# A change to a kernel

A Trainium2 kernel in raw Bass. Each change is traced through the code before it is run; then its result is given, and at the end why.

## The inputs

From the reference program:

~~~python
kernel_name = 'mk_xattn_ffn_d1_seqx_r8_9e84fe'
~~~

The reference program's inputs, by name, type and shape:

~~~text
x: float32 [4, 256, 256]
ctx_1024: float32 [4, 256, 128]
L0_xattn_Wq: float32 [256, 2048]
L0_xattn_Wk: float32 [128, 2048]
L0_xattn_Wv: float32 [128, 2048]
L0_xattn_Wo: float32 [2048, 256]
L0_xattn_gq: float32 [128]
L0_xattn_gk: float32 [128]
L0_ffn_W_fc: float32 [1024, 256]
L0_ffn_W_proj: float32 [256, 1024]
~~~

## The kernel

This version passes the check below. Parts that the changes do not touch are left out, as marked.

~~~python
import math
import concourse.bass as bass
from concourse import mybir
from contextlib import ExitStack
def xattn_ffn(nc, x, ctx, Wq, Wk, Wv, Wo, gq, gk, W_fc, W_proj, out):
    f32 = mybir.dt.float32
    f32r = mybir.dt.float32r
    bf16 = mybir.dt.bfloat16
    ALU = mybir.AluOpType
    ACT = mybir.ActivationFunctionType
    AX = mybir.AxisListType
    P = 128
    B, SQ, DIM = x.shape
    SKV, CD = ctx.shape[1:]
    D = gq.shape[0]
    H = Wq.shape[1] // D
    HID = W_fc.shape[0]
    GROUP = 64
    NT = B * SQ // P
    KC = DIM // P
    HT = HID // P
# ... lines 22 to 25 left out
    PAIRS = H // 2
    STEPS = B * PAIRS
    UT = 2 * KT
    NG = 2 * KC * HID // GROUP
    CHUNKS = 16
    CG = NG // CHUNKS
# ... lines 32 to 37 left out
    flat3 = "p a b -> p (a b)"
    es = ExitStack()
    with es:
        def sb(name, shape, dt=f32):
            return es.enter_context(nc.sbuf_tensor(name, shape, dt))
# ... lines 43 to 46 left out
        Wqr = [sb(f"Wqr{i}", [P, KC, 2 * D]) for i in range(2)]
        Wkr = [sb(f"Wkr{i}", [P, 2 * D]) for i in range(2)]
        Wvr = sb("Wvr", [P, H, D])
# ... lines 50 to 56 stand in the diff
        ones = sb("ones", [P, 1])
        mhalf = sb("mhalf", [P, NT])
        stats = sb("stats", [P, NT, 6])
# ... lines 60 to 63 left out
        xTh = sb("xTh", [P, B, KC, SQ], f32r)
        xTl = sb("xTl", [P, B, KC, SQ], f32r)
# ... lines 66 to 69 left out
        WvT = sb("WvT", [P, H, CD])
        WWh = sb("WWh", [P, H, DIM], f32r)
        WWl = sb("WWl", [P, H, DIM], f32r)
        wb = Wvr[:, :, :].rearrange(flat3).bitcast(bf16).rearrange("p (n k) -> p n k", k=GROUP)
        gsum = sb("gsum", [P, CG])
        gsr = [sb(f"gsr{i}", [P, CG], bf16) for i in range(2)]
        wpos = [sb(f"wpos{i}", [P, CG, GROUP], bf16) for i in range(2)]
        wneg = [sb(f"wneg{i}", [P, CG, GROUP], bf16) for i in range(2)]
        wt = Wor[:, 0:H // 2, :].rearrange(flat3).bitcast(bf16).rearrange("p (n k) -> p n k", k=GROUP)
        w1b = wt[:, 0:NG // 2, :].rearrange(flat3).rearrange("p (j d) -> p j d", j=HT)
# ... lines 80 to 89 stand in the diff
        rr = sb("rr", [P, 2 * UT])
        qn = sb("qn", [P, UT, D])
        kn = sb("kn", [P, UT, D])
# ... lines 93 to 98 left out
        rs = [sb(f"rs{u}", [P, QT]) for u in range(2)]
        Pr = [sb(f"Pr{u}", [P, QT, SKV]) for u in range(2)]
        PTh = [sb(f"PTh{u}", [P, KT, SQ], f32r) for u in range(2)]
# ... lines 102 to 107 stand in the diff
        fv = sb("fv", [P, NT])
        fr = sb("fr", [P, NT])
        yo = xn
        sTh = WWh[:, :, :].rearrange(flat3).rearrange("p (j t) -> p j t", j=HT)
        sTl = WWl[:, :, :].rearrange(flat3).rearrange("p (j t) -> p j t", j=HT)
# ... lines 113 to 115 left out
        bB = bank("bB")
        bS = [bank("bS0"), bank("bS1")]
        bT = [bank("bT0"), bank("bT1")]
        bO = bank("bO")
# ... lines 120 to 127 left out
        s_ffn = [sem("s_ffn0"), sem("s_ffn1")]
# ... lines 129 to 142 left out
        xl_done = sem("xl_done")
# ... lines 144 to 147 left out
        ww_done = sem("ww_done")
        wwh_done = sem("wwh_done")
        wwl_done = sem("wwl_done")
        t_wb = sem("t_wb")
# ... lines 152 to 159 left out
        wqh_done = sem("wqh_done")
        wql_done = sem("wql_done")
        wkh_done = sem("wkh_done")
        wkl_done = sem("wkl_done")
        q_done = sem("q_done")
        k_done = sem("k_done")
# ... lines 166 to 170 left out
        kn_done = sem("kn_done")
# ... lines 172 to 187 left out
        ol_done = [sem("ol_done0"), sem("ol_done1")]
        y_done = sem("y_done")
# ... lines 190 to 206 left out
        wv_banks = [bO, bY, bS[0], bS[1]]
        ww_banks = [bO, bY]
        wt_banks = [bA, bB, bA, bB]
# ... lines 210 to 236 stand in the diff
                hs_ = slice(m * H // 2, (m + 1) * H // 2)
                sp.dma_start(Wor[:, hs_, :], Wo.rearrange("(h p) n -> p h n", p=P)[:, hs_, :]).then_inc(s_wo[m], 16)
            sp.dma_start(xt[:, 0:QT, :], x_v[:, 0:QT, :]).then_inc(s_x[0], 16)
            load_k(0)
            sp.dma_start(ct[:, 0:KT, :], ctx_v[:, 0:KT, :]).then_inc(s_c[0], 16)
            load_q(0)
            sp.dma_start(ct[:, KT:NT, :], ctx_v[:, KT:NT, :]).then_inc(s_c[1], 16)
            load_k(1)
            load_q(1)
            sp.dma_start(Wvr[:, :, :], Wv.rearrange("p (h d) -> p h d", d=D)).then_inc(s_wv, 16)
            load_wo(0)
            load_k(2)
# ... lines 249 to 263 stand in the diff
            sp.wait_ge(s_out, 16 * NT // 2)
        @block.gpsimd
        def _(gp):
# ... lines 267 to 274 left out
            def ln_rstd(call, b, rows=1):
                s = slice(b * QT, (b + rows) * QT)
                gp.wait_ge(s_lnv, call)
# ... lines 278 to 300 stand in the diff
                gp.tensor_scalar(sse[:, :], ss[:, :], EPS * D, None, ALU.add).then_inc(sse_done, 1)
                gp.wait_ge(sse_done, n + 1)
                if n >= 1:
                    gp.wait_ge(qn_done, n)
                    gp.wait_ge(kn_done, n)
                gp.tensor_tensor(rr[:, :], sse[:, :], mhalf[:, 0:2 * UT], ALU.pow).then_inc(r_done, 1)
            def norm_p(n, u):
                gp.wait_ge(rec_done[u], n + 1)
                for t in range(QT):
                    last = gp.tensor_scalar(Pr[u][:, t, :], Pr[u][:, t, :], rs[u][:, t:t + 1], 1.0,
                                            ALU.mult, ALU.mult)
                last.then_inc(pn_done[u], 1)
            def ctx_low(b):
                gp.wait_ge(ch_done, b + 1)
                s = slice(KT * b, KT * (b + 1))
                gp.tensor_tensor(cl[:, s, :], ct[:, s, :], ch[:, s, :].bitcast(f32), ALU.subtract).then_inc(cl_done, 1)
            def ternary(c):
                p = c % 2
                gp.wait_ge(t_pn, c + 1)
                if c == 0:
                    gp.wait_ge(ww_done, PAIRS)
                gp.tensor_tensor(wpos[p][:, :, :], wpos[p][:, :, :], wneg[p][:, :, :], ALU.subtract).then_inc(t_dif, 1)
                gp.wait_ge(t_dif, c + 1)
                gp.tensor_tensor(wt[:, CG * c:CG * (c + 1), :], wpos[p][:, :, :],
                                 gsr[p][:, :].unsqueeze(2).broadcast_to([P, CG, GROUP]), ALU.mult).then_inc(t_done, 1)
# ... lines 326 to 329 left out
            split_q_lo(0)
            ctx_low(0)
            gp.wait_ge(sqk_done, 1)
            gp.tensor_scalar(sse[:, UT:2 * UT], ss[:, UT:2 * UT], EPS * D, None, ALU.add).then_inc(ssek0_done, 1)
# ... lines 334 to 337 left out
            gp.wait_ge(sqq_done, 1)
            gp.tensor_scalar(sse[:, 0:UT], ss[:, 0:UT], EPS * D, None, ALU.add).then_inc(sse_done, 1)
            gp.wait_ge(sse_done, 1)
# ... lines 341 to 367 stand in the diff
                gp.tensor_tensor(fr[:, g * T4:(g + 1) * T4], fv[:, g * T4:(g + 1) * T4], mhalf[:, 0:T4],
                                 ALU.pow).then_inc(fr_done, 1)
            for m in range(2 * HT - 1):
                g, j = divmod(m, HT)
                gp.wait_ge(h4_done, m + 1)
                if j == 0:
                    gp.tensor_scalar(ha[:, g, :], h4[m % 3], 1.0, 1.0, ALU.mult, ALU.mult).then_inc(ha_done, 1)
# ... lines 375 to 377 left out
                if m == HT + 2:
# ... lines 379 to 381 left out
        def _(act):
            act.dma_start(gqt[:, :], gq.rearrange("(p o) -> p o", o=1)).then_inc(s_g, 16)
            act.dma_start(gkt[:, :], gk.rearrange("(p o) -> p o", o=1)).then_inc(s_g, 16)
            def ctx_hi(n, src):
                act.wait_ge(ct_turned, n + 1)
                s = C_TILES[n]
                act.activation(cTh[:, s, :].rearrange(flat3), src, ACT.Copy).then_inc(cth_done, 1)
            def ctx_copy(b):
                s = slice(KT * b, KT * (b + 1))
                act.activation(ch[:, s, :], ct[:, s, :], ACT.Copy).then_inc(ch_done, 1)
            def x_hi(call):
                b, src = X_CALLS[call - 1]
                act.wait_ge(x_turned, call)
                act.activation(xTh[:, b, :, :].rearrange(flat3), src[:, :], ACT.Copy).then_inc(xh_done, 1)
            def square_k(n):
                act.wait_ge(k_done, n + 1)
                if n >= 1:
                    act.wait_ge(sse_done, n)
                for j in range(UT):
                    last = act.activation(sqj[:, UT + j, :], bB[:, j * D:(j + 1) * D], ACT.Square,
                                          accum_out=ss[:, UT + j:UT + j + 1])
                last.then_inc(sqk_done, 1)
            def square_q(n):
                act.wait_ge(q_done, n + 1)
                if n >= 1:
                    act.wait_ge(sse_done, n)
                for j in range(UT):
                    last = act.activation(sqj[:, j, :], bA[:, j * D:(j + 1) * D], ACT.Square,
                                          accum_out=ss[:, j:j + 1])
                last.then_inc(sqq_done, 1)
            def q_hi(n):
                act.wait_ge(qt_done, n + 1)
                if n >= 1:
                    act.wait_ge(s_done[1], n)
                act.activation(qh[:, :, :].rearrange(flat3), bT[0][:, :], ACT.Copy).then_inc(qh_done, 1)
            def k_hi(n):
                act.wait_ge(kt_done, n + 1)
                act.activation(kh[:, :, :].rearrange(flat3), bT[1][:, :], ACT.Copy, scale=gg[:, 0:1]).then_inc(kh_done, 1)
            def exps(n, u):
                act.wait_ge(nb_done[u], n + 1)
                if n >= 1:
                    act.wait_ge(pt_done[u], n)
                for t in range(QT):
                    last = act.activation(Pr[u][:, t, :], bS[u][:, t * SKV:(t + 1) * SKV], ACT.Exp,
                                          bias=nb[u][:, t:t + 1], scale=1.0, accum_out=su[u][:, t:t + 1])
                last.then_inc(exp_done[u], 1)
            def p_hi(n, u):
                act.wait_ge(pt_done[u], n + 1)
                if n >= 1:
                    act.wait_ge(av_done[u], n)
                act.activation(PTh[u][:, :, :].rearrange(flat3), bT[u][:, :], ACT.Copy).then_inc(pth_done[u], 1)
# ... lines 433 to 444 stand in the diff
            def ww_hi(n):
                act.wait_ge(ww_done, n + 1)
                act.activation(WWh[:, 2 * n:2 * n + 2, :].rearrange(flat3), ww_banks[n % 2][:, :],
                               ACT.Copy).then_inc(wwh_done, 1)
            def weights(n):
                act.wait_ge(w_turned, n + 1)
                act.activation((w1T[:, n, :] if n < 2 else w2T[:, 4 * (n - 2):4 * (n - 2) + 4, :].rearrange(flat3)),
                               wt_banks[n][:, :].bitcast(bf16), ACT.Copy).then_inc(wT_act, 1)
# ... lines 453 to 457 left out
            def hidden(m):
                g, j = divmod(m, HT)
# ... lines 460 to 463 left out
                elif j >= HT - 2:
                    act.wait_ge(y_done, 2 * (STEPS - HT + 1 + j))
                act.activation(sTh[:, j, :], bank_[:, :], ACT.Copy).then_inc(sh_done, 1)
                if m >= 3:
                    act.wait_ge(ha_done, m - 2)
                act.activation(h4[m % 3], bank_[:, :], ACT.Square).then_inc(h4_done, 1)
            act.wait_ge(s_const, 3)
# ... lines 471 to 477 stand in the diff
            square_k(0)
            ctx_hi(1, bS[1][:, :])
            ctx_hi(2, bS[0][:, KT * P:2 * KT * P])
            square_q(0)
# ... lines 482 to 535 stand in the diff
                if m + 2 < 2 * HT:
                    relu(m + 2)
                if m == 3:
                    x_hi(8)
        @block.tensor
        def _(pe):
# ... lines 542 to 550 left out
            def turn_x(call):
                b, dst = X_CALLS[call - 1]
                pe.wait_ge(s_xn, call)
                for c in range(KC):
                    for t in range(QT):
                        last = pe.transpose(dst[:, (QT * c + t) * P:(QT * c + t + 1) * P],
                                            xn[:, QT * b + t, c * P:(c + 1) * P], ident[:, :])
# ... lines 558 to 575 stand in the diff
                    pe.wait_ge(qn_done, n)
                for t in range(QT):
# ... lines 578 to 584 stand in the diff
                if n == 0:
                    pe.wait_ge(xl_done, 1)
                if n >= 2:
                    pe.wait_ge(ptl_done[0], n - 1)
                for t in range(QT):
                    for u in range(2):
                        last = pe.transpose(bT[0][:, u * SQ + t * P:u * SQ + (t + 1) * P], qn[:, 2 * t + u, :], ident[:, :])
                last.then_inc(qt_done, 1)
            def turn_k(n):
                pe.wait_ge(kn_done, n + 1)
                if n >= 2:
                    pe.wait_ge(ptl_done[1], n - 1)
                for t in range(KT):
                    for u in range(2):
                        last = pe.transpose(bT[1][:, u * SKV + t * P:u * SKV + (t + 1) * P], kn[:, 2 * t + u, :], ident[:, :])
                last.then_inc(kt_done, 1)
            def scores(n, u):
# ... lines 602 to 604 left out
                if n == 0:
                    pe.wait_ge(wvt_done, H // 4)
# ... lines 607 to 613 left out
            def turn_p(n, u):
                pe.wait_ge(pn_done[u], n + 1)
                ahead = min(n + 2, STEPS)
                pe.wait_ge(kl_done if u else ql_done, ahead)
                for t in range(QT):
                    for k in range(KT):
                        last = pe.transpose(bT[u][:, k * SQ + t * P:k * SQ + (t + 1) * P],
                                            Pr[u][:, t, k * P:(k + 1) * P], ident[:, :])
                last.then_inc(pt_done[u], 1)
            def attend(n, u):
                b, p = divmod(n, PAIRS)
# ... lines 625 to 627 left out
                if u == 1:
                    pe.wait_ge(ol_done[0], n + 1)
                elif n >= 1:
# ... lines 631 to 646 stand in the diff
                    pe.wait_ge(wwl_done, PAIRS)
                for t in range(QT):
                    s = slice(t * P, (t + 1) * P)
                    last = three(bY[:, t * DIM:(t + 1) * DIM], Oh[u][:, s], Ol[u][:, s],
                                 WWh[:, 2 * p + u, :], WWl[:, 2 * p + u, :],
                                 first and t == 0, False, skip_group_check=True)
                last.then_inc(y_done, 1)
# ... lines 654 to 659 left out
            def wv_wo(n):
# ... lines 661 to 670 left out
                last.then_inc(ww_done, 1)
            def turn_w(n):
                if n == 0:
                    pe.wait_ge(t_done, CHUNKS)
                    pe.wait_ge(qn_done, STEPS)
                if n == 1:
                    pe.wait_ge(kn_done, STEPS)
# ... lines 678 to 695 left out
            turn_x(1)
            keys(0)
            pe.wait_ge(s_c[1], 16)
            turn_ctx(1, bS[1])
            turn_ctx(2, bS[0][:, KT * P:2 * KT * P])
            queries(0)
# ... lines 702 to 753 stand in the diff
                    pe.wait_ge(wT_act, 2)
                    pe.wait_ge(wT_dve, 1)
                if m == 1:
                    pe.wait_ge(wT_dve, 2)
                if m == 2:
                    pe.wait_ge(ptl_done[0], STEPS)
                if j == 0:
                    pe.wait_ge(xl_done, B + 2 * (g + 1))
# ... lines 762 to 764 left out
                for c in range(KC):
                    w = w1T[:, c, j * P:(j + 1) * P]
                    pe.matmul(dst, w, xTh[:, 2 * g:2 * g + 2, c, :], start=c == 0, stop=False)
                    last = pe.matmul(dst, w, xTl[:, 2 * g:2 * g + 2, c, :], start=False, stop=c == KC - 1)
                last.then_inc(f1_done, 1)
            def down(m):
                g, j = divmod(m, HT)
                pe.wait_ge(sl_done, m + 1)
                if m == 0:
                    for u in range(2):
                        pe.wait_ge(exp_done[u], STEPS)
                if m == HT:
                    pe.wait_ge(x1_done, B)
                    pe.wait_ge(ol_done[1], STEPS)
                for t in range(T4):
                    dst = f_banks[g][t // 2][:, (t % 2) * DIM:(t % 2 + 1) * DIM]
                    s = slice(t * P, (t + 1) * P)
                    for part in (sTh, sTl):
                        last = pe.matmul(dst, part[:, j, s], w2T[:, j, :], start=j == 0 and t % 2 == 0 and part is sTh,
                                         stop=False, skip_group_check=True)
                last.then_inc(f2_done, 1)
            def sums_f(g):
                parts = [ha[:, g, :]]
                if g == 0:
                    pe.wait_ge(ha_done, HT)
                    pe.wait_ge(xl_done, 2 * B)
                else:
                    pe.wait_ge(ha_done, 2 * HT - 1)
                    pe.wait_ge(h4_done, 2 * HT)
                    parts.append(h4[(2 * HT - 1) % 3])
                for t in range(T4):
                    col = g * T4 + t
                    for n, part in enumerate(parts):
# ... lines 798 to 804 stand in the diff
            project(STEPS - 1, 0)
            up(2)
            project(STEPS - 1, 1)
            for m in range(2 * HT):
                if m == 2 * HT - 1:
                    sums_f(1)
                down(m)
                if m + 3 < 2 * HT:
                    up(m + 3)
                if m == 2:
                    turn_x(8)
                if m == HT + 1:
                    sums_f(0)
        @block.vector
        def _(dve):
            def ln_first(b, rows=1):
                for t in range(b * QT, (b + rows) * QT):
                    last = dve.bn_stats(stats[:, t, :], xt[:, t, :])
                last.then_inc(s_st, 1)
            def ln_second(b, call, rows=1):
                dve.wait_ge(s_st, call)
                for t in range(b * QT, (b + rows) * QT):
                    last = dve.bn_aggr(mv[:, t, :], stats[:, t, :])
                last.then_inc(s_mv, 1)
                dve.wait_ge(s_mv, call)
                s = slice(b * QT, (b + rows) * QT)
                dve.tensor_scalar(lnv[:, s], mv[:, s, 1], EPS, None, ALU.add).then_inc(s_lnv, 1)
            def ln_norm(b, call):
                dve.wait_ge(s_rstd, call)
                for t in range(b * QT, (b + 1) * QT):
                    last = dve.tensor_scalar(xn[:, t, :], xt[:, t, :], mv[:, t, 0:1], rstd[:, t:t + 1],
                                             ALU.subtract, ALU.mult)
                last.then_inc(s_xn, 1)
            def low(dst, src, hi):
                return dve.tensor_tensor(dst, src, hi.bitcast(f32), ALU.subtract)
            def ctx_lo(n, src):
                dve.wait_ge(cth_done, n + 1)
                s = C_TILES[n]
                low(cTl[:, s, :].rearrange(flat3), src, cTh[:, s, :].rearrange(flat3)).then_inc(ctl_done, 1)
            def x_lo(call):
                b, src = X_CALLS[call - 1]
                dve.wait_ge(xh_done, call)
                low(xTl[:, b, :, :].rearrange(flat3), src[:, :], xTh[:, b, :, :].rearrange(flat3)).then_inc(xl_done, 1)
            def q_norm(n):
                dve.wait_ge(r_done, n + 1)
                if n >= 1:
                    dve.wait_ge(qt_done, n)
                dve.tensor_tensor(qn[:, :, :], bA[:, :].rearrange("p (t d) -> p t d", t=UT),
                                  rr[:, 0:UT].unsqueeze(2).broadcast_to([P, UT, D]), ALU.mult).then_inc(qn_done, 1)
            def k_norm(n):
                if n == 0:
                    dve.wait_ge(rk0_done, 1)
                else:
                    dve.wait_ge(kt_done, n)
                dve.tensor_tensor(kn[:, :, :], bB[:, :].rearrange("p (t d) -> p t d", t=UT),
                                  rr[:, UT:2 * UT].unsqueeze(2).broadcast_to([P, UT, D]), ALU.mult).then_inc(kn_done, 1)
            def q_lo(n):
                dve.wait_ge(qh_done, n + 1)
                low(ql[:, :, :].rearrange(flat3), bT[0][:, :], qh[:, :, :].rearrange(flat3)).then_inc(ql_done, 1)
            def k_lo(n):
                dve.wait_ge(kh_done, n + 1)
                dve.scalar_tensor_tensor(kl[:, :, :].rearrange(flat3), bT[1][:, :], gg[:, 0:1],
                                         kh[:, :, :].rearrange(flat3).bitcast(f32),
                                         ALU.mult, ALU.subtract).then_inc(kl_done, 1)
            def maxes(n, u):
                dve.wait_ge(s_done[u], n + 1)
                dve.tensor_reduce(nb[u][:, :], bS[u][:, :].rearrange("p (t k) -> p t k", t=QT), AX.X,
                                  ALU.max, negate=True).then_inc(nb_done[u], 1)
            def recip(n, u):
                dve.wait_ge(exp_done[u], n + 1)
                if n >= 1:
                    dve.wait_ge(pn_done[u], n)
                dve.reciprocal(rs[u][:, :], su[u][:, :]).then_inc(rec_done[u], 1)
            def p_lo(n, u):
                dve.wait_ge(pth_done[u], n + 1)
                low(PTl[u][:, :, :].rearrange(flat3), bT[u][:, :], PTh[u][:, :, :].rearrange(flat3)).then_inc(ptl_done[u], 1)
            def o_lo(n, u):
                dve.wait_ge(oh_done[u], n + 1)
                low(Ol[u][:, :], bO[:, u * SQ:(u + 1) * SQ], Oh[u][:, :]).then_inc(ol_done[u], 1)
            def t_scale(c):
                w2x = wb[:, CG * c:CG * (c + 1), :]
                dve.wait_ge(t_wb, c + 1)
# ... lines 887 to 890 left out
                dve.tensor_scalar(gsr[c % 2][:, :], gsum[:, :], 0.5 / GROUP, CLIP, ALU.mult, ALU.max).then_inc(t_scr, 1)
            def t_compare(c):
                w2x = wb[:, CG * c:CG * (c + 1), :]
                scale = gsr[c % 2][:, :].unsqueeze(2).broadcast_to([P, CG, GROUP])
                dve.wait_ge(t_scr, c + 1)
                dve.tensor_tensor(wpos[c % 2][:, :, :], w2x, scale, ALU.is_gt)
                dve.scalar_tensor_tensor(wneg[c % 2][:, :, :], w2x, -1.0, scale, ALU.mult, ALU.is_gt).then_inc(t_pn, 1)
            def residual(b):
                dve.wait_ge(y_done, 2 * PAIRS * (b + 1))
                dst = xt[:, QT * b:QT * (b + 1), :].rearrange(flat3)
                dve.tensor_tensor(dst, bY[:, :], dst, ALU.add).then_inc(x1_done, 1)
            def ww_lo(n):
                dve.wait_ge(wwh_done, n + 1)
                s = slice(2 * n, 2 * n + 2)
                low(WWl[:, s, :].rearrange(flat3), ww_banks[n % 2][:, :], WWh[:, s, :].rearrange(flat3)).then_inc(wwl_done, 1)
            def weights(n):
                dve.wait_ge(w_turned, n + 1)
                dve.tensor_copy((w1T[:, n, :] if n < 2 else w2T[:, 4 * (n - 2):4 * (n - 2) + 4, :].rearrange(flat3)),
                                wt_banks[n][:, :].bitcast(bf16)).then_inc(wT_dve, 1)
            dve.wait_ge(s_x[0], 16)
            ln_first(0)
            ln_second(0, 1)
            ctx_lo(0, bS[0][:, 0:KT * P])
            ln_norm(0, 1)
            dve.wait_ge(s_g, 32)
            dve.scalar_tensor_tensor(gg[:, :], gqt[:, :], math.sqrt(D), gkt[:, :], ALU.mult, ALU.mult).then_inc(s_gg, 1)
            x_lo(1)
            ctx_lo(1, bS[1][:, :])
            ctx_lo(2, bS[0][:, KT * P:2 * KT * P])
# ... lines 920 to 987 stand in the diff
                dve.tensor_tensor(u, u, hr[m % 2], ALU.mult).then_inc(hs_done, 1)
            def hidden_lo(m):
                dve.wait_ge(sh_done, m + 1)
                dve.wait_ge(h4_done, m + 1)
                low(sTl[:, m % HT, :], h_banks[m % 3][:, :], sTh[:, m % HT, :]).then_inc(sl_done, 1)
            def mean_square(g):
                dve.wait_ge(fs_done, g + 1)
                dve.tensor_scalar(fv[:, g * T4:(g + 1) * T4], fs_bank[:, g * T4:(g + 1) * T4], 1.0 / HID, EPS_F,
                                  ALU.mult, ALU.add).then_inc(fv_done, 1)
            def finish(g, half):
                dve.wait_ge(fr_done, g + 1)
                dve.wait_ge(f2_done, HT * (g + 1))
                for t in range(2):
                    src = f_banks[g][half][:, t * DIM:(t + 1) * DIM]
                    n = g * T4 + 2 * half + t
                    last = dve.scalar_tensor_tensor(yo[:, n, :], src, fr[:, n:n + 1], xt[:, n, :], ALU.mult, ALU.add)
# ... lines 1004 to 1010 stand in the diff
            hidden_lo(1)
            residual(B - 1)
            dve.wait_ge(x1_done, B)
            ln_first(B - 1)
            ln_second(B - 1, B + 2)
            ln_norm(B - 1, B + 2)
            for m in range(2, 2 * HT):
                if m + 1 < 2 * HT:
                    relu_square(m + 1)
                hidden_lo(m)
                if m == 3:
                    x_lo(8)
                if m == HT + 2:
# ... lines 1024 to 1048 left out
~~~

## The check

Each version is built for the chip and then run in the instruction-level simulator with its race detector on. The run must end, and the outputs must be finite and agree with the reference within bounds. A version can fail by a data race, a semaphore race, a deadlock, NaN or inf, wrong values, a read of memory that it has not written, or a refusal by the build. The simulator fills memory that was never written with NaN and refuses most reads of bytes that still belong to an earlier tile. The race detector takes semaphore waits and drains, with what follows from them, as order. Queue order serves between TensorE's matmuls and transposes, except in the row-tile case below; on another engine it does not order a compute instruction's write after an earlier compute instruction's read, whatever the distance. It also counts as data races, when nothing orders them, two engines on one PSUM bank and 32-partition quadrant, reads included; two matmuls from different row tiles of one tiling mode into one bank and quadrant; and two Pool instructions in which different Q7 cores both read or both write the same 16 partitions, the cores being counted from each operand's start partition. A wait on an engine's compute instruction covers its earlier compute instructions. Most reads of SBUF or PSUM bytes last written under another tensor's name are refused, padding included.

## Change 1, to the kernel above

~~~diff
--- before.py
+++ after.py
@@ -50,7 +50,6 @@
         Wor = sb("Wor", [P, H, DIM])
         gqt = sb("gqt", [P, 1])
         gkt = sb("gkt", [P, 1])
-        fpr = sb("fpr", [P, NG, GROUP])
         gg = sb("gg", [P, 1])
         ident = sb("ident", [P, P])
         identb = sb("identb", [P, P], bf16)
@@ -80,10 +79,9 @@
         w2b = wt[:, NG // 2:NG, :].rearrange(flat3).rearrange("p (c h) -> p c h", c=KC)
         w1T = sb("w1T", [P, KC, HID], f32r)
         w2T = sb("w2T", [P, HT, DIM], f32r)
-        Wqh = sb("Wqh", [P, KC, 2 * D], f32r)
-        Wql = sb("Wql", [P, KC, 2 * D], f32r)
-        Wkh = sb("Wkh", [P, 2 * D], f32r)
-        Wkl = sb("Wkl", [P, 2 * D], f32r)
+        Wqk = sb("Wqk", [P, 2 * PAIRS * KC * D], f32r)
+        Wkh = sb("Wkh", [P, PAIRS, 2 * D], f32r)
+        Wkl = sb("Wkl", [P, PAIRS, 2 * D], f32r)
         sqj = sb("sqj", [P, 2 * UT, D], bf16)
         ss = sb("ss", [P, 2 * UT])
         sse = sb("sse", [P, 2 * UT])
@@ -102,6 +100,15 @@
         PTl = [sb(f"PTl{u}", [P, KT, SQ], f32r) for u in range(2)]
         Oh = [sb(f"Oh{u}", [P, SQ], f32r) for u in range(2)]
         Ol = [sb(f"Ol{u}", [P, SQ], f32r) for u in range(2)]
+        def kept(place, n):
+            part = place[:, n * KC * 2 * D:(n + 1) * KC * 2 * D]
+            return part.rearrange("p (c n) -> p c n", c=KC)
+        homes = [(w1T[:, :, :].rearrange(flat3), 0), (w1T[:, :, :].rearrange(flat3), 2),
+                 (w2T[:, :, :].rearrange(flat3), 0), (w2T[:, :, :].rearrange(flat3), 2)]
+        homes += [(Wqk, 2 * p) for p in range(PAIRS - len(homes))]
+        Wqh = [kept(place, n) for place, n in homes]
+        Wql = [kept(place, n + 1) for place, n in homes]
+        fpr = [place.rearrange(flat3).rearrange("p (n k) -> p n k", k=GROUP) for place in (WvT[:, :, :], Wor[:, H // 2:H, :])]
         hr = [qn[:, :, :].rearrange(flat3), kn[:, :, :].rearrange(flat3)]
         h4 = [Wor[:, H // 2 + 2 * n:H // 2 + 2 * n + 2, :].rearrange(flat3) for n in range(3)]
         ha = ct[:, :, :].rearrange(flat3).rearrange("p (g t) -> p g t", g=2)
@@ -210,27 +217,25 @@
         h_banks = [bA, bB, bT[0]]
         f_banks = [[bS[0], bS[1]], [bO, bY]]
         fs_bank = bT[1]
-        X_CALLS = [(0, bT[0]), (1, bO), (2, bO), (3, bO), (0, bO), (1, bO), (2, bO), (3, bT[1])]
-        X_AT = {4: 2, 5: 3, 6: 4, 13: 5, 21: 6, 29: 7}
+        X_CALLS = [(0, bT[0]), (1, bB), (2, bB), (3, bB), (0, bB), (1, bB), (2, bB), (3, bT[1])]
+        X_AT = {2: 2, 3: 3, 4: 4, 11: 5, 19: 6, 27: 7}
         C_TILES = [slice(0, KT), slice(KT, KT + 4), slice(KT + 4, NT)]
         def pair(n):
             return 0 <= n < STEPS
-        def cast_at(c):
-            return 3 + 22 * c // (CHUNKS - 1)
-        def chunks_at(i, stage):
-            return [c for c in range(CHUNKS) if cast_at(c) + stage == i]
+        def chunk(c):
+            return 0 <= c < CHUNKS
         block = es.enter_context(nc.Block())
         @block.sync
         def _(sp):
             def load_k(n):
                 if n >= 2:
                     sp.wait_ge(wkl_done, n - 1)
-                p = 2 * D * (n % PAIRS)
+                p = 2 * D * n
                 sp.dma_start(Wkr[n % 2][:, :], Wk[:, p:p + 2 * D]).then_inc(s_wk[n % 2], 16)
             def load_q(n):
                 if n >= 2:
                     sp.wait_ge(wql_done, n - 1)
-                p = 2 * D * (n % PAIRS)
+                p = 2 * D * n
                 sp.dma_start(Wqr[n % 2][:, :, :],
                              Wq.rearrange("(c p) n -> p c n", p=P)[:, :, p:p + 2 * D]).then_inc(s_wq[n % 2], 16)
             def load_wo(m):
@@ -249,15 +254,16 @@
             load_q(2)
             load_wo(1)
             sp.dma_start(xt[:, QT:NT, :], x_v[:, QT:NT, :]).then_inc(s_x[1], 16)
-            sp.dma_start(fpr[:, 0:NG // 2, :].rearrange(flat3).rearrange("p (j d) -> p j d", j=HT),
-                         W_fc.rearrange("(j p) d -> p j d", p=P)).then_inc(s_ffn[0], 16)
             load_k(3)
             load_q(3)
-            sp.dma_start(fpr[:, NG // 2:NG, :].rearrange(flat3).rearrange("p (t h) -> p t h", t=KC),
-                         W_proj.rearrange("(t p) h -> p t h", p=P)).then_inc(s_ffn[1], 16)
-            for n in range(4, STEPS):
+            for n in range(4, PAIRS):
                 load_k(n)
                 load_q(n)
+            sp.wait_ge(ww_done, PAIRS)
+            sp.dma_start(fpr[0].rearrange(flat3).rearrange("p (j d) -> p j d", j=HT),
+                         W_fc.rearrange("(j p) d -> p j d", p=P)).then_inc(s_ffn[0], 16)
+            sp.dma_start(fpr[1].rearrange(flat3).rearrange("p (t h) -> p t h", t=KC),
+                         W_proj.rearrange("(t p) h -> p t h", p=P)).then_inc(s_ffn[1], 16)
             for n in range(NT // 2):
                 sp.wait_ge(yo_done, n + 1)
                 sp.dma_start(out_v[:, 2 * n:2 * n + 2, :], yo[:, 2 * n:2 * n + 2, :]).then_inc(s_out, 16)
@@ -278,23 +284,17 @@
                 gp.tensor_tensor(rstd[:, s], lnv[:, s], mhalf[:, 0:QT * rows], ALU.pow).then_inc(s_rstd, 1)
             def split_k_hi(n):
                 gp.wait_ge(s_wk[n % 2], 16 * (n // 2 + 1))
-                if n >= 1:
-                    gp.wait_ge(k_done, n)
-                gp.tensor_scalar(Wkh[:, :], Wkr[n % 2][:, :], 1.0, 1.0, ALU.mult, ALU.mult).then_inc(wkh_done, 1)
+                gp.tensor_scalar(Wkh[:, n, :], Wkr[n % 2][:, :], 1.0, 1.0, ALU.mult, ALU.mult).then_inc(wkh_done, 1)
             def split_k_lo(n):
                 gp.wait_ge(wkh_done, n + 1)
-                gp.tensor_tensor(Wkl[:, :], Wkr[n % 2][:, :], Wkh[:, :].bitcast(f32),
+                gp.tensor_tensor(Wkl[:, n, :], Wkr[n % 2][:, :], Wkh[:, n, :].bitcast(f32),
                                  ALU.subtract).then_inc(wkl_done, 1)
             def split_q_hi(n):
                 gp.wait_ge(s_wq[n % 2], 16 * (n // 2 + 1))
-                if n >= 1:
-                    gp.wait_ge(q_done, n)
-                gp.tensor_scalar(Wqh[:, :, :].rearrange(flat3), Wqr[n % 2][:, :, :].rearrange(flat3), 1.0, 1.0,
-                                 ALU.mult, ALU.mult).then_inc(wqh_done, 1)
+                gp.tensor_scalar(Wqh[n], Wqr[n % 2][:, :, :], 1.0, 1.0, ALU.mult, ALU.mult).then_inc(wqh_done, 1)
             def split_q_lo(n):
                 gp.wait_ge(wqh_done, n + 1)
-                gp.tensor_tensor(Wql[:, :, :].rearrange(flat3), Wqr[n % 2][:, :, :].rearrange(flat3),
-                                 Wqh[:, :, :].rearrange(flat3).bitcast(f32), ALU.subtract).then_inc(wql_done, 1)
+                gp.tensor_tensor(Wql[n], Wqr[n % 2][:, :, :], Wqh[n].bitcast(f32), ALU.subtract).then_inc(wql_done, 1)
             def norms(n):
                 gp.wait_ge(sqk_done, n + 1)
                 gp.wait_ge(sqq_done, n + 1)
@@ -341,27 +341,29 @@
             gp.tensor_tensor(rr[:, 0:UT], sse[:, 0:UT], mhalf[:, 0:UT], ALU.pow).then_inc(r_done, 1)
             split_q_hi(1)
             split_q_lo(1)
+            split_q_hi(2)
+            split_q_lo(2)
             for i in range(-1, STEPS):
-                if pair(i + 3):
+                if pair(i + 2):
+                    norms(i + 2)
+                if i + 3 < PAIRS:
                     split_k_hi(i + 3)
                     split_k_lo(i + 3)
-                if pair(i):
-                    norm_p(i, 1)
-                for c in chunks_at(i, 3):
-                    ternary(c)
-                if i == 2:
+                if chunk(i - 11):
+                    ternary(i - 11)
+                if pair(i + 1):
+                    norm_p(i + 1, 0)
+                if i + 4 < PAIRS:
+                    split_q_hi(i + 4)
+                    split_q_lo(i + 4)
+                if pair(i + 1):
+                    norm_p(i + 1, 1)
+                if i == 1:
                     ln_rstd(2, 1, B - 1)
+                if 1 <= i < B:
+                    ctx_low(i)
                 if i > PAIRS and i % PAIRS == 2:
                     ln_rstd(2 + i // PAIRS, i // PAIRS - 1)
-                if pair(i + 2):
-                    norms(i + 2)
-                if pair(i + 3):
-                    split_q_hi(i + 3)
-                    split_q_lo(i + 3)
-                if pair(i + 1):
-                    norm_p(i + 1, 0)
-                if 2 <= i < B + 1:
-                    ctx_low(i - 1)
             ln_rstd(B + 2, B - 1)
             def rsqrt_f(g):
                 gp.wait_ge(fv_done, g + 1)
@@ -433,12 +435,13 @@
             def o_hi(n, u):
                 act.wait_ge(av_done[u], n + 1)
                 if n >= 1:
-                    act.wait_ge(y_done, 2 * n - u)
+                    act.wait_ge(y_done, 2 * n - 1 + u)
                 act.activation(Oh[u][:, :], bO[:, u * SQ:(u + 1) * SQ], ACT.Copy).then_inc(oh_done[u], 1)
             def ternary(c):
-                act.wait_ge(s_ffn[c // (CHUNKS // 2)], 16)
+                half, k = divmod(c, CHUNKS // 2)
+                act.wait_ge(s_ffn[half], 16)
                 act.activation(wb[:, CG * c:CG * (c + 1), :].rearrange(flat3),
-                               fpr[:, CG * c:CG * (c + 1), :].rearrange(flat3), ACT.Copy, scale=2.0).then_inc(t_wb, 1)
+                               fpr[half][:, CG * k:CG * (k + 1), :].rearrange(flat3), ACT.Copy, scale=2.0).then_inc(t_wb, 1)
             def wv_copy(n):
                 act.wait_ge(wv_turned, n + 1)
                 act.activation(WvT[:, 4 * n:4 * n + 4, :].rearrange(flat3), wv_banks[n][:, :], ACT.Copy).then_inc(wvt_done, 1)
@@ -471,7 +474,7 @@
             act.activation(sqj[:, 0, 0:1], ones[:, :], ACT.Exp).then_inc(s_table, 1)
             ctx_hi(0, bS[0][:, 0:KT * P])
             act.wait_ge(s_wq[0], 16)
-            act.activation(Wqh[:, :, :].rearrange(flat3), Wqr[0][:, :, :].rearrange(flat3), ACT.Copy).then_inc(wqh_done, 1)
+            act.activation(Wqh[0], Wqr[0][:, :, :], ACT.Copy).then_inc(wqh_done, 1)
             ctx_copy(0)
             x_hi(1)
             act.wait_ge(s_table, 1)
@@ -482,54 +485,49 @@
             for n in range(H // 4):
                 wv_copy(n)
             act.wait_ge(s_gg, 1)
-            q_hi(0)
-            k_hi(0)
-            square_k(1)
-            for i in range(-1, STEPS):
-                if pair(i + 2):
-                    square_q(i + 2)
+            for i in range(-2, STEPS + 1):
+                if pair(i + 1):
+                    k_hi(i + 1)
+                if pair(i + 2) and i > -2:
+                    square_k(i + 2)
                 if pair(i - 1):
                     o_hi(i - 1, 1)
+                if i == STEPS:
+                    break
                 if i == -1:
                     ww_hi(0)
                     ww_hi(1)
-                if i == 0:
-                    ww_hi(4)
-                    ww_hi(5)
-                if pair(i):
-                    p_hi(i, 0)
-                if pair(i + 1):
-                    exps(i + 1, 0)
-                if i in X_AT:
-                    x_hi(X_AT[i])
-                if pair(i):
-                    p_hi(i, 1)
-                if pair(i + 1):
-                    exps(i + 1, 1)
-                if i == -1:
                     ww_hi(2)
                     ww_hi(3)
                 if i == 0:
                     ww_hi(6)
                     ww_hi(7)
+                if chunk(i - 8):
+                    ternary(i - 8)
+                if pair(i):
+                    p_hi(i, 0)
+                    p_hi(i, 1)
+                if pair(i + 1):
+                    exps(i + 1, 0)
                 if pair(i):
                     o_hi(i, 0)
-                if i == STEPS - 1:
-                    break
                 if pair(i + 2):
                     q_hi(i + 2)
-                    k_hi(i + 2)
+                if i in X_AT:
+                    x_hi(X_AT[i])
+                if pair(i + 1):
+                    exps(i + 1, 1)
+                if i == -1:
+                    ww_hi(4)
+                    ww_hi(5)
                 if pair(i + 3):
-                    square_k(i + 3)
+                    square_q(i + 3)
                 if 1 <= i < B:
                     ctx_copy(i)
-                for c in chunks_at(i, 0):
-                    ternary(c)
                 if i == STEPS - 2:
                     weights(0)
             weights(2)
             relu(0)
-            o_hi(STEPS - 1, 1)
             relu(1)
             for m in range(2 * HT):
                 hidden(m)
@@ -558,18 +556,20 @@
                 last.then_inc(x_turned, 1)
             def keys(n):
                 b = n // PAIRS
-                pe.wait_ge(wkl_done, n + 1)
+                pe.wait_ge(wkl_done, min(n + 1, PAIRS))
                 if n % PAIRS == 0:
                     pe.wait_ge(ctl_done, min(b + 1, 3))
+                if n - 3 in X_AT:
+                    pe.wait_ge(xl_done, X_AT[n - 3])
                 if n >= 1:
                     pe.wait_ge(kn_done, n)
                 for t in range(KT):
                     last = three(bB[:, t * 2 * D:(t + 1) * 2 * D], cTh[:, KT * b + t, :], cTl[:, KT * b + t, :],
-                                 Wkh[:, :], Wkl[:, :], True, True)
+                                 Wkh[:, n % PAIRS, :], Wkl[:, n % PAIRS, :], True, True)
                 last.then_inc(k_done, 1)
             def queries(n):
                 b = n // PAIRS
-                pe.wait_ge(wql_done, n + 1)
+                pe.wait_ge(wql_done, min(n + 1, PAIRS))
                 if n % PAIRS == 0:
                     pe.wait_ge(xl_done, b + 1)
                 if n >= 1:
@@ -578,7 +578,7 @@
                     s = slice(t * P, (t + 1) * P)
                     for c in range(KC):
                         last = three(bA[:, t * 2 * D:(t + 1) * 2 * D], xTh[:, b, c, s], xTl[:, b, c, s],
-                                     Wqh[:, c, :], Wql[:, c, :], c == 0, c == KC - 1)
+                                     Wqh[n % PAIRS][:, c, :], Wql[n % PAIRS][:, c, :], c == 0, c == KC - 1)
                 last.then_inc(q_done, 1)
             def turn_q(n):
                 pe.wait_ge(qn_done, n + 1)
@@ -631,16 +631,14 @@
                     pe.wait_ge(ol_done[1], n)
                 if n == 0 and u == 0:
                     pe.wait_ge(wwl_done, PAIRS - 1)
-                if u == 0 and n in X_AT:
-                    pe.wait_ge(xl_done, X_AT[n])
                 for k in range(KT):
                     last = three(bO[:, u * SQ:(u + 1) * SQ], ch[:, KT * b + k, :], cl[:, KT * b + k, :],
                                  PTh[u][:, k, :], PTl[u][:, k, :], k == 0, k == KT - 1)
                 last.then_inc(av_done[u], 1)
-            def project(n, u, order=1):
+            def project(n, u):
                 b, p = divmod(n, PAIRS)
                 pe.wait_ge(ol_done[u], n + 1)
-                first = p == 0 and u == order
+                first = p == 0 and u == 0
                 if first and b:
                     pe.wait_ge(x1_done, b)
                 if n == 0:
@@ -702,52 +700,50 @@
             pe.wait_ge(s_wv, 16)
             for n in range(H // 4):
                 turn_wv(n)
-            for i in range(-1, STEPS):
-                if pair(i - 1):
-                    attend(i - 1, 0)
-                if pair(i + 1):
-                    turn_q(i + 1)
-                if pair(i + 2):
-                    keys(i + 2)
-                if pair(i + 1):
-                    turn_k(i + 1)
-                if pair(i + 2):
-                    queries(i + 2)
-                if i == -1:
-                    wv_wo(0)
-                    wv_wo(1)
-                if i == 0:
-                    wv_wo(4)
-                    wv_wo(5)
-                if i == STEPS - 2:
-                    turn_w(0)
-                if i == STEPS - 1:
-                    turn_w(2)
+            for i in range(-2, STEPS):
                 if pair(i - 1):
                     attend(i - 1, 1)
                 if pair(i):
                     turn_p(i, 0)
-                if i == STEPS - 1:
-                    turn_w(3)
+                if pair(i - 1):
+                    project(i - 1, 0)
                 if pair(i + 1):
                     scores(i + 1, 0)
+                if pair(i):
+                    turn_p(i, 1)
+                if pair(i - 1):
+                    project(i - 1, 1)
+                if pair(i + 1):
                     scores(i + 1, 1)
                 if i == -1:
+                    wv_wo(4)
+                    wv_wo(5)
+                if pair(i):
+                    attend(i, 0)
+                if pair(i + 2):
+                    turn_q(i + 2)
+                if i in X_AT:
+                    pe.wait_ge(kn_done, i + 3)
+                    turn_x(X_AT[i])
+                if pair(i + 3):
+                    queries(i + 3)
+                    keys(i + 3)
+                if pair(i + 2):
+                    turn_k(i + 2)
+                if i == -2:
+                    wv_wo(0)
+                    wv_wo(1)
                     wv_wo(2)
                     wv_wo(3)
-                if i == 0:
+                if i == -1:
                     wv_wo(6)
                     wv_wo(7)
-                if i in X_AT:
-                    pe.wait_ge(ol_done[1], i)
-                    turn_x(X_AT[i])
-                if pair(i - 1):
-                    project(i - 1, 1)
-                    project(i - 1, 0)
+                if i == STEPS - 3:
+                    turn_w(0)
                 if i == STEPS - 2:
                     turn_w(1)
-                if pair(i):
-                    turn_p(i, 1)
+                    turn_w(2)
+                    turn_w(3)
             def up(m):
                 g, j = divmod(m, HT)
                 if m == 0:
@@ -798,7 +794,6 @@
                         last = pe.matmul(fs_bank[:, col:col + 1], part[:, t * P:(t + 1) * P], ones[:, :],
                                          start=n == 0, stop=n == len(parts) - 1)
                 last.then_inc(fs_done, 1)
-            attend(STEPS - 1, 0)
             up(0)
             attend(STEPS - 1, 1)
             up(1)
@@ -920,68 +915,63 @@
             k_norm(0)
             q_norm(0)
             q_lo(0)
-            k_lo(0)
-            for i in range(-2, STEPS):
-                if pair(i):
-                    o_lo(i, 1)
-                if i == -2:
+            for i in range(-1, STEPS + 1):
+                if pair(i + 1):
+                    k_lo(i + 1)
+                if pair(i - 1):
+                    o_lo(i - 1, 1)
+                if i == STEPS:
+                    break
+                if i == -1:
                     ww_lo(0)
                     ww_lo(1)
+                    ww_lo(2)
+                    ww_lo(3)
+                if i == 0:
+                    ww_lo(6)
+                    ww_lo(7)
+                if pair(i + 1):
+                    maxes(i + 1, 0)
+                if pair(i):
+                    p_lo(i, 0)
+                if pair(i + 2):
+                    q_norm(i + 2)
+                if pair(i + 1):
+                    maxes(i + 1, 1)
+                    recip(i + 1, 0)
+                if pair(i + 2):
+                    k_norm(i + 2)
+                if pair(i):
+                    p_lo(i, 1)
+                    o_lo(i, 0)
+                if i > 0 and i % PAIRS == 0:
+                    residual(i // PAIRS - 1)
+                if pair(i + 2):
+                    q_lo(i + 2)
+                if i in X_AT:
+                    x_lo(X_AT[i])
+                if pair(i + 1):
+                    recip(i + 1, 1)
                 if i == -1:
                     ww_lo(4)
                     ww_lo(5)
-                if pair(i + 2):
-                    maxes(i + 2, 0)
-                if pair(i + 2):
-                    maxes(i + 2, 1)
-                if pair(i + 1):
-                    p_lo(i + 1, 0)
-                if i + 1 in X_AT:
-                    x_lo(X_AT[i + 1])
-                if pair(i + 3):
-                    q_norm(i + 3)
-                    k_norm(i + 3)
-                for c in chunks_at(i + 1, 2):
-                    t_compare(c)
-                for c in chunks_at(i + 1, 1):
-                    t_scale(c)
-                if i >= 0 and i % PAIRS == PAIRS - 1 and i < STEPS - 1:
-                    residual(i // PAIRS)
-                if pair(i + 2):
-                    recip(i + 2, 0)
-                if pair(i + 1):
-                    p_lo(i + 1, 1)
-                if i == -2:
-                    ww_lo(2)
-                    ww_lo(3)
-                if i == -1:
-                    ww_lo(6)
-                    ww_lo(7)
-                if pair(i + 1):
-                    o_lo(i + 1, 0)
-                if pair(i + 3):
-                    q_lo(i + 3)
-                if pair(i + 2):
-                    recip(i + 2, 1)
-                if pair(i + 3):
-                    k_lo(i + 3)
-                if i == STEPS - 3:
-                    weights(1)
+                if chunk(i - 10):
+                    t_compare(i - 10)
+                if chunk(i - 9):
+                    t_scale(i - 9)
                 if i == 0:
                     dve.wait_ge(s_x[1], 16)
                     ln_first(1, B - 1)
                     ln_second(1, 2, B - 1)
-                if 2 <= i < B + 1:
-                    ln_norm(i - 1, 2)
-                if i >= PAIRS and i < STEPS - 1:
-                    b = i // PAIRS - 1
-                    if i % PAIRS == 0:
-                        ln_first(b)
-                        ln_second(b, 3 + b)
-                    if i % PAIRS == 3:
-                        ln_norm(b, 3 + b)
+                if 1 <= i < B:
+                    ln_norm(i, 2)
+                if i > PAIRS and i % PAIRS == 1:
+                    ln_first(i // PAIRS - 1)
+                    ln_second(i // PAIRS - 1, 2 + i // PAIRS)
+                if i > PAIRS and i % PAIRS == 2:
+                    ln_norm(i // PAIRS - 1, 2 + i // PAIRS)
                 if i == STEPS - 2:
-                    break
+                    weights(1)
             def relu_square(m):
                 dve.wait_ge(hr_done, m + 1)
                 u = h_banks[m % 3][:, :]
@@ -1004,7 +994,6 @@
                 last.then_inc(yo_done, 1)
             weights(3)
             relu_square(0)
-            o_lo(STEPS - 1, 1)
             relu_square(1)
             hidden_lo(0)
             relu_square(2)
~~~

### Trace

1. Hunks in order.
   - `fpr` loses its own tensor. `Wqh`/`Wql` become lists over `w1T`, `w2T`, `Wqk`; `Wkh`/`Wkl` gain a `PAIRS` axis; `fpr` becomes views of `WvT` and upper `Wor`.
   - `X_CALLS` moves from bO to bB, `X_AT` shifts, `chunk` replaces `chunks_at`.
   - Sync: K/Q loads stop at `PAIRS`; the FFN loads wait on `ww_done`.
   - Pool: splits drop their `k_done`/`q_done` waits; loop reordered.
   - ACT: `o_hi` wait, `ternary` halves, loop over `range(-2, STEPS + 1)`, tail `o_hi(STEPS - 1, 1)` removed.
   - PE: `keys`, `queries`, `attend`, `project` waits; loop reordered; tail `attend(STEPS - 1, 0)` removed.
   - DVE: loop over `range(-1, STEPS + 1)`, tail `o_lo(STEPS - 1, 1)` removed.

2. Sizes. `wv_wo(0)` to `wv_wo(7)` with `ww_done` waited to `PAIRS` give PAIRS = 8, H = 16. `Wo` rows `(h p)` give D = 128. Four `X_CALLS` rows give B = 4, STEPS = 32. The bank views give KC = KT = QT = 2, UT = 4, and `wb` gives HID = 1024, HT = 8, NG = 64, CG = 4.

3. Do the views fit? Each `kept` part is 2*2*128 = 512 words. `w1T` has 2*1024 = 2048 words, parts 0 to 3. `w2T` has 8*256 = 2048, parts 0 to 3. `Wqk` has 4096, and its homes start at 0, 2, 4, 6, so parts 0 to 7. `fpr[0]` and `fpr[1]` are 2048 words each, 32 groups of 64. All are exact.

4. Space. Printed large tensors: Wqr 4096, Wkr 2048, Wvr 8192, Wor 16384, ident 512, identb 256, xTh/xTl 16384, WvT 8192, WWh/WWl 32768, w1T/w2T 16384, Wqk 16384, Wkh/Wkl 16384, sqj 2048, qn/kn 4096, Pr 4096, PTh/PTl 8192, Oh/Ol 4096, wpos/wneg 2048; sum 162560 bytes. The declarations of xt, xn, ct, cTh, cTl, ch, cl, qh, ql, kh, kl are left out; their uses suggest 45056 more. No overflow shows.

5. Do the FFN loads overwrite live bytes? `sp.wait_ge(ww_done, PAIRS)` follows every `wv_wo`, the users of `WvT` and `Wor`. Later `h4` writes upper `Wor` on ACT after ACT's own reads of `fpr[1]`. The chain `t_wb`, `t_pn`, `t_done`, `w_turned`, then `act.wait_ge(w_turned, n + 1)` orders those reads first.

6. Are the weights in `w1T`/`w2T` still read when `weights` overwrites them? The last `queries(31)` is PE trip 28; `turn_w(0)` is trip 29. `w_turned` therefore covers those reads. Dropping the split waits is safe because each pair now has its own bytes, written once; `keys`/`queries` wait `min(n + 1, PAIRS)`.

7. bB shared with x transposes. At PE trip 2, `pe.wait_ge(kn_done, 5)` means `k_norm(4)` has read bB. `turn_x(2)` writes, `x_hi(2)` and `x_lo(2)` read, and `keys(5)` waits `xl_done` 2 since 5 - 3 is in `X_AT`. Call 5 at trip 11 needs `s_xn` 5; `ln_norm(0, 3)` runs in DVE trip 10. Consistent.

8. `o_hi` wait. Projects now go u = 0, then 1. `o_hi(n, 0)` must follow project(n-1, 0), count 2n - 1; `o_hi(n, 1)` must follow project(n-1, 1), count 2n. `2 * n - 1 + u` gives both. At PE trip i, `project(i - 1, 0)` precedes `attend(i, 0)`, so there is no cycle there.

9. First trips. PE trip -2: `turn_q(0)`, `queries(1)`, `keys(1)`, `turn_k(0)`, `wv_wo(0..3)`. ACT trip -2: `q_hi(0)`, `square_q(1)`; trip -1: `k_hi(0)`, `square_k(1)`, `ww_hi(0..3)`, `exps(0, 0)`. DVE trip -1: `k_lo(0)`, `ww_lo(0..3)`, `maxes(0, 0)`, `q_norm(1)`. Pool trip -1 starts with `norms(1)`, fed by `square_q(1)` and `square_k(1)`. Each producer stands earlier than its waiter. The inner waits of `scores` and `wv_wo` are left out.

10. Middle trip, i = 12. ACT casts chunk 4, DVE compares chunk 2 and scales chunk 3, Pool finishes chunk 1. `ternary(1)` waits `t_pn` 2, raised in DVE trip 11. `attend(12, 0)` waits `ol_done[1]` 12 from `o_lo(11, 1)`, early in DVE trip 12. This flows.

11. Last trips on PE. Trip 30 issues `turn_w(1)`, `turn_w(2)`, `turn_w(3)`; ACT `weights(0)` and DVE `weights(1)` end their trip 30. Trip 31 starts with `attend(30, 1)` and issues `attend(31, 0)`. The loop ends at 31, so `attend(31, 1)` is only in the tail: `up(0)`, `attend(STEPS - 1, 1)`, `up(1)`.

12. Does ACT's last trip depend on that tail? At i = 32, `pair(31)` holds, so `o_hi(31, 1)` is issued before the `break`. Its first line is `act.wait_ge(av_done[u], n + 1)`, that is `av_done[1]` ≥ 32. Only `attend` raises it, so 32 needs `attend(31, 1)`. `weights(2)` stands after the loop, behind this wait in ACT's queue.

13. What does `up(0)` wait for? Under `if m == 0:` stands `pe.wait_ge(wT_act, 2)`. `wT_act` rises only in ACT's `weights`, called as `weights(0)` at i = 30 and `weights(2)` after the loop. Before `weights(2)` the value is 1. So PE stops in `up(0)` for `weights(2)`; ACT stops in `o_hi(31, 1)` for `attend(31, 1)`; and that lies behind `up(0)` on PE. Before the change, ACT issued `weights(2)` and `relu(0)` ahead of `o_hi(STEPS - 1, 1)`; the move closed the cycle. The Trainium skill's PSUM page says ScalarE's queue is strict FIFO and TensorE's matmuls keep program order, so neither can pass its wait.

14. DVE does not help: `o_lo(31, 1)` waits `oh_done[1]` 32 from the stuck `o_hi`, so DVE stops there too. Sync waits for `yo_done`, which never comes.

15. Weighing. The views, the bB hand-over and the `o_hi` counts close on printed lines. The cycle of step 13 holds on every schedule, with counts 1 against 2 and 31 against 32. Nothing printed suggests an earlier race. The forecast is a hang at the turn from attention to the feed-forward part.

Verdict before the run: it deadlocks (chance of passing: 3 in 100).

### Result

The version deadlocked.

~~~text
DeadlockException: Deadlock detected!
simulate(): machine quiescent with 11 timeline(s) still parked — deadlock:
  Core 0: ACT waits for PE, PE waits for ACT.
  Core 0: ACT is stuck at I-1989 (EventSemaphore, just before kernel.py:439): av_done1 (Sem180) is 31 and must be >= 32. PE I-5234 (Matmult, kernel.py:543) would add 1, but comes 11 instructions after I-5222, where PE is stuck.
  Core 0: PE is stuck at I-5222 (EventSemaphore, just before kernel.py:763): wT_act (Sem143) is 1 and must be >= 2. ACT I-1992 (Activation, kernel.py:454) would add 1, but comes 2 instructions after I-1989, where ACT is stuck.
  Core 0: PL is stuck at I-676 (TensorTensor, kernel.py:284): s_lnv (Sem120) is 5 and must be >= 6. DVE I-6618 (TensorScalarPtr, kernel.py:826) would add 1, but comes 14 instructions after I-6594, where DVE is stuck.
  Core 0: DVE is stuck at I-6594 (TensorTensor, kernel.py:834): oh_done1 (Sem182) is 31 and must be >= 32. ACT I-1990 (Activation, kernel.py:439) would add 1, but comes 1 instruction after I-1989, where ACT is stuck.
  Core 0: SP is
~~~

## Trying a fix

Step 13 of the trace found it. The message's av_done1 31 against 32 is ACT's `o_hi(31, 1)`, and wT_act 1 against 2 is PE's `up(0)`. The printed slip is PE's tail order, so `attend(STEPS - 1, 1)` must precede `up(0)`. The SP line is cut.

~~~diff
--- before.py
+++ after.py
@@ -795,6 +795,6 @@
                                          start=n == 0, stop=n == len(parts) - 1)
                 last.then_inc(fs_done, 1)
+            attend(STEPS - 1, 1)
             up(0)
-            attend(STEPS - 1, 1)
             up(1)
             project(STEPS - 1, 0)
~~~

`attend(31, 1)` needs `ol_done[0]` 32 and, likely, `ptl_done[1]` 32. Both come from DVE trip 31, which the message shows as passed. Then `o_hi(31, 1)` runs, `weights(2)` lifts `wT_act` to 2, and `up(0)` follows. No count changes, and `bO` is not touched by `up`. The remaining risk is a race in the feed-forward part over the reused `Wor` or `ct`, hidden until now; its printed chains close. Chance of passing: 87 in 100.

The patched version passed the check.

The run confirms that the swap cures the hang and that no second fault shows in the check; the patched version was not run on a chip. The try calls PE's tail order the slip, but that order is older than the change and was sound with ACT's old tail; `attend(STEPS - 1, 1)` must precede `up(0)` only because ACT now issues its last `o_hi` before `weights(2)`. By the printed order, moving `o_hi(STEPS - 1, 1)` and `o_lo(STEPS - 1, 1)` out of the ACT and DVE loops and back to their old places in the tails should also end the hang. The patch gives up issuing `up(0)` while `attend(31, 1)` waits.

## Why change 1 failed

The deciding rule comes from code and message: an engine passes its waits in program order. Before the change, ACT issued `weights(2)` ahead of its last `o_hi`, so PE could have `up(0)` ahead of its last `attend`. The Trainium skill's page on debugging hangs lists unsatisfiable semaphore waits as a cause of hangs, so a chip would hang too (not run).

The trace in hindsight. The forecast of the trace was right, and by the real cause. Steps 11 to 13 decided it, and they hold. Step 4's sum recounts to 162560.

The result settles steps 12 to 14 for ACT, PE and DVE. Step 14 does not mention Pool, which the message shows parked. Its claim about Sync is not confirmed, since the message breaks off at "SP is". Steps 4 and 9 rested partly on left-out lines, as they said; the simulator reached the tail and the patched version passed, so their doubts are closed for the check.

To carry over. When a software-pipelined loop absorbs a tail call, list what formerly stood before that call on its engine. Then check whether the call's wait is fed, directly or through other engines, by an instruction that carries or stands behind a wait for one of those displaced instructions.
